# A change to a kernel

A Trainium2 kernel in Tile. Each change is traced through the code before it is run; then its result is given, and at the end why.

## The inputs

From the reference program:

~~~python
kernel_name = 'mk_perceiver_d2_seqx_r4_71cb23'
~~~

The reference program's inputs, by name, type and shape:

~~~text
x: float32 [2, 256, 256]
ctx_512: float32 [2, 4096, 128]
L0_xattn_Wq: float32 [256, 256]
L0_xattn_Wkv: float32 [512, 128]
L0_xattn_Wo: float32 [256, 256]
L0_attn_conv_w: float32 [256, 1, 4]
L0_attn_conv_b: float32 [256]
L0_attn_A: float32 [256, 16]
L0_attn_Bp_w: float32 [16, 256]
L0_attn_Bp_b: float32 [16]
L0_attn_Cp_w: float32 [16, 256]
L0_attn_Cp_b: float32 [16]
L0_attn_D: float32 [256]
L0_attn_gate_w: float32 [256, 256]
L0_attn_gate_b: float32 [256]
L0_attn_out_w: float32 [256, 256]
L0_attn_out_b: float32 [256]
L0_attn_ln_g: float32 [256]
L0_attn_ln_b: float32 [256]
L0_ffn_w_freq_real: float32 [256, 256]
L0_ffn_w_freq_imag: float32 [256, 256]
L0_ffn_bias: float32 [256]
L1_xattn_Wq: float32 [256, 256]
L1_xattn_bq: float32 [256]
L1_xattn_Wk: float32 [128, 256]
L1_xattn_bk: float32 [256]
L1_xattn_Wv: float32 [128, 256]
L1_xattn_bv: float32 [256]
L1_attn_wq: float32 [256, 256]
L1_attn_bq: float32 [256]
L1_attn_wk: float32 [256, 256]
L1_attn_bk: float32 [256]
L1_attn_wv: float32 [256, 256]
L1_attn_bv: float32 [256]
L1_attn_wo: float32 [256, 256]
L1_attn_bo: float32 [256]
L1_ffn_W1: float32 [8, 1024, 256]
L1_ffn_W2: float32 [8, 256, 1024]
L1_ffn_Wr: float32 [8, 256]
~~~

## The kernel

This version passes the check below. Parts that the changes do not touch are left out, as marked.

~~~python
import math
from contextlib import ExitStack
from itertools import chain
import concourse.bass as bass
import concourse.tile as tile
from concourse import mybir
from concourse.masks import make_identity
F32 = mybir.dt.float32
AF = mybir.ActivationFunctionType
ALU = mybir.AluOpType
AX = mybir.AxisListType
P = 128
B, NQ, D = 2, 256, 256
NT = B * NQ // P
NC, CD = 4096, 128
H, DH = 16, 16
NG = 4
VW = DH + 1
NS = 16
E, FF = 8, 1024
NF = FF // P
TOP_Q = min(NQ, max(1, int(math.log(NQ))))
TOP_E = 2
EPS = 1e-5
BOUND = 1e30
LOWEST = -3.0e38
ORDER = "".join(
# ... lines 28 to 40 left out
def perceiver(tc: tile.TileContext, d: dict, out: bass.AP):
    with ExitStack() as ctx:
        again = layers(ctx, tc, d, out, general=False)
    with tc.If(again > 0):
        with ExitStack() as ctx:
            layers(ctx, tc, d, out, general=True)
def layers(ctx: ExitStack, tc: tile.TileContext, d: dict, out: bass.AP, general: bool):
    nc = tc.nc
    pool = lambda name, bufs: tc.tile_pool(name=name, bufs=bufs)
    const = ctx.enter_context(pool("const", 1))
    acts = ctx.enter_context(pool("acts", 1))
    small = ctx.enter_context(pool("small", 4))
    big = ctx.enter_context(pool("big", 1))
    first_banks = ExitStack()
    psum = lambda name, bufs: first_banks.enter_context(
        tc.tile_pool(name=name, bufs=bufs, space=bass.MemoryType.PSUM)
    )
    pools = {"": psum("ps0", 8)}
    def bank(name):
        return pools[""].tile([P, 512], F32, tag="bank", name=name)
    def large(tag, name):
        return big.tile([P, 4096], F32, tag=tag, name=name)
    def banks(name):
        return pools["pairs"].tile([P, 2, 512], F32, tag="banks", name=name)
    ident = const.tile([P, P], F32, tag="ident", name="ident")
    make_identity(nc, ident)
    negm = const.tile([P, 2, 4, 32], F32, tag="negm", name="negm")
    nc.gpsimd.memset(negm, 0.0)
    def load(name, shape, src, eng=None):
        t = const.tile(shape, F32, tag=name, name=name)
        (eng or nc.sync).dma_start(out=t, in_=src)
        return t
    def load_w(name, eng=None):
        src = d[name]
        k, n = src.shape
        return load(name, [P, k // P, n], src.rearrange("(c p) n -> p c n", p=P), eng)
    x = const.tile([P, NT, D], F32, tag="x", name="x")
    ctxT = [large(f"ctx{b}", f"ctxT{b}") for b in range(B)]
    def load_x(b):
        nc.sync.dma_start(
            out=x[:, 2 * b : 2 * b + 2, :], in_=d["x"][b * NQ : (b + 1) * NQ].rearrange("(t p) e -> p t e", p=P)
        )
    def load_ctxT(b, c, eng):
        s = slice(c * NC // 4, (c + 1) * NC // 4)
        eng.dma_start(out=ctxT[b][:, s], in_=d["ctxT"][b, :, s])
    load_x(0)
    wk0 = load_w("l0_wk", nc.scalar)
    load_ctxT(0, 0, nc.sync)
    wq0 = const.tile([P, 2, NG * P], F32, tag="l0_wq", name="l0_wq")
# ... lines 90 to 92 left out
    for c in range(1, 4):
        load_ctxT(0, c, nc.sync)
    nc.sync.dma_start(out=wq0[:, :, P:], in_=wq_src[:, :, P:])
    load_x(1)
    one0 = const.tile([P, 1], F32, tag="one0", name="one0")
    nc.gpsimd.memset(one0, 0.0)
    for j in range(4):
        nc.gpsimd.memset(one0[32 * j : 32 * j + 1, :], 1.0)
    cols = const.tile([P, 2, d["cols"].shape[1]], F32, tag="cols", name="cols")
    wo0, bcw, gate_w, out_w, x1_wq, x1_wkT, x1_wv, a1_wq, a1_wk, a1_wv, a1_wo, wr = (
        const.tile([P, d[n].shape[0] // P, d[n].shape[1]], F32, tag=n, name=n)
# ... lines 104 to 108 left out
    bcb = const.tile([P, 2 * NS], F32, tag="l0_bcb", name="l0_bcb")
    nrow = d["rows"].shape[0]
    rows = const.tile([P, nrow, D], F32, tag="rows", name="rows")
    a1_qb = const.tile([P, NG], F32, tag="a1_qb", name="a1_qb")
    a1_kb = const.tile([P, NG], F32, tag="a1_kb", name="a1_kb")
    def late(t, *src):
        def load(behind):
            nc.gpsimd.tensor_copy(t[:, 0, :1] if len(t.shape) == 3 else t[:, :1], behind)
            for o, i in src:
                nc.gpsimd.dma_start(out=o, in_=i)
        return load
    def ctxT1(c):
        o = ctxT[1][:, c * NC // 4 : (c + 1) * NC // 4]
        return late(o, (o, d["ctxT"][1, :, c * NC // 4 : (c + 1) * NC // 4]))
    LATE = [ctxT1(c) for c in range(4)] + [
# ... lines 124 to 141 left out
        def __init__(self, engine):
            self.engine = engine
        def __getattr__(self, name):
            def call(*args, **kw):
                i = getattr(self.engine, name)(*args, **kw)
                return tc.keep_in_program_order(i) if in_order[0] else i
            return call
    te, ve, se = Engine(nc.tensor), Engine(nc.vector), Engine(nc.scalar)
    def rstd_of(mv):
        n = mv.shape[1]
        r = small.tile([P, n], F32, tag="rstd", name="rstd")
        ve.tensor_scalar_add(r, mv[:, :, 1], EPS)
        ve.reciprocal(r, r)
        yield
        se.activation(r, r, AF.Sqrt)
        yield
        return r
    def rstd_by_vector(mv):
        n = mv.shape[1]
        v = small.tile([P, n], F32, tag="rstd", name="var")
        r = small.tile([P, n], F32, tag="rstd", name="rstd")
        t = small.tile([P, n], F32, tag="rstd", name="rt")
# ... lines 164 to 167 left out
        for _ in range(4):
# ... lines 169 to 173 left out
    def normalised(src, dst, rstd_of=rstd_of):
        n = src.shape[1]
        st = small.tile([P, n, 6], F32, tag="bnst", name="bnst")
        mv = small.tile([P, n, 2], F32, tag="bnmv", name="bnmv")
        for t in range(n):
            ve.bn_stats(st[:, t, :], src[:, t, :])
            ve.bn_aggr(mv[:, t, :], st[:, t, :])
            yield
        r = yield from rstd_of(mv)
        for t in range(n):
            ve.tensor_scalar(
                dst[:, t, :], src[:, t, :], mv[:, t, 0:1], r[:, t : t + 1], ALU.subtract, ALU.mult
            )
            yield
    def turned(src, dst, ps):
        for c in range(2):
            for t in range(2):
                te.transpose(
                    ps[:, c * NQ + t * P : c * NQ + (t + 1) * P], src[:, t, c * P : (c + 1) * P], ident
                )
        yield
        se.copy(dst.rearrange("p c n -> p (c n)"), ps)
        yield
    XN = lambda b: acts.tile([P, 2, D], F32, tag=f"xn{b}", name=f"xn{b}")
    XNT = lambda b: acts.tile([P, 2, NQ], F32, tag=f"xnT{b}", name=f"xnT{b}")
    def of(b):
        return x[:, 2 * b : 2 * b + 2, :]
    def project(ps, w, cs, src):
        for c in range(2):
            te.matmul(ps, lhsT=w[:, c, cs], rhs=src[:, c, :], start=(c == 0), stop=(c == 1))
    def project_rows(ps, src, t, w):
        for c in range(2):
            te.matmul(
                ps, lhsT=src[:, c, t * P : (t + 1) * P], rhs=w[:, c, :], start=(c == 0), stop=(c == 1)
            )
    def lowest_of(m, negm):
        for qt in range(2):
            ve.tensor_scalar_mul(negm[:, qt, :, 0], m(qt), -1.0)
    def lower(q, negm, ps):
        for qt in range(2):
            te.transpose(
                ps[:, qt * P : (qt + 1) * P], negm[:, qt, :, :].rearrange("p j r -> p (j r)"), ident
            )
        yield
        ve.tensor_tensor(q, q, ps[:, :NQ], ALU.add)
        yield
    def add_rows(b, src, w, bank):
        srcT = XNT(b)
        yield from turned(src, srcT, bank("ps_tr"))
        ps = bank("ps_wo")
        for t in range(2):
            project_rows(ps[:, t * D : (t + 1) * D], srcT, t, w)
            yield
        ve.tensor_tensor(of(b), of(b), ps.rearrange("p (t e) -> p t e", t=2), ALU.add)
        yield
    NB = 2 * E - 1
    ALWAYS = E + 4
    DIRECT = 3
    STORED = ALWAYS - 2
    route = ctx.enter_context(pool("route", 1))
    above = route.tile([P, P], F32, tag="above", name="above")
    ones = route.tile([P, P], F32, tag="ones", name="ones")
    first_slot = route.tile([P, E], F32, tag="first_slot", name="first_slot")
    rank = route.tile([P, E], F32, tag="rank", name="rank")
    further = route.tile([P, E - 1], F32, tag="further", name="further")
    dram = ctx.enter_context(tc.tile_pool(name="dram", bufs=1, space=bass.MemoryType.DRAM))
    x_slots = dram.tile([NB * P, D], F32, tag="x_slots", name="x_slots")
    y_slots = dram.tile([STORED * P, D], F32, tag="y_slots", name="y_slots")
    def route_constants(zeros):
        nc.gpsimd.memset(above, 1.0)
        nc.gpsimd.affine_select(
            out=above, in_=above, pattern=[[1, P]], compare_op=ALU.is_gt, fill=0.0, base=0, channel_multiplier=-1
        )
        nc.gpsimd.memset(ones, 1.0)
        for t, step, base in ((first_slot, P, 0), (rank, -1, E), (further, 1, 0)):
            nc.gpsimd.iota(
                t, pattern=[[step, t.shape[1]]], base=base, channel_multiplier=0, allow_small_or_imprecise_dtypes=True
            )
        nc.gpsimd.memset(zeros, 0.0)
        for k in range(NB):
            nc.gpsimd.dma_start(out=x_slots[k * P : (k + 1) * P, :], in_=zeros)
    spectral = const.tile([P, 2, D], F32, tag="l0_wk", name="spectral")
    decay = const.tile([P, 2, NS], F32, tag="decay", name="decay")
    sp, U, STATE = {}, {}, {}
    def spectral_loads():
        m = large("K0", "sp").rearrange("p (i c n) -> p i c n", i=8, c=2)
        for i, name in enumerate(("wr", "wi", "cos", "sin", "ncos", "reT", "nimT")):
            sp[name] = m[:, i, :, :]
            if i < 4:
                nc.sync.dma_start(out=sp[name], in_=d["l0_" + name].rearrange("(c p) n -> p c n", p=P))
    def spectral_matrix(bank):
        def product(terms, dst, scale):
            ps = bank("ps_f")
            for i in range(2):
                for n, (l, r) in enumerate(terms):
                    for c in range(2):
                        te.matmul(
                            ps[:, i * D : (i + 1) * D], lhsT=l[:, c, i * P : (i + 1) * P], rhs=r[:, c, :],
                            start=(n == 0 and c == 0), stop=(n == len(terms) - 1 and c == 1),
                        )
                    yield
            se.mul(dst.rearrange("p i n -> p (i n)"), ps, scale)
            yield
# ... lines 277 to 283 left out
    qk_b = const.tile([P, 4], F32, tag="qk_b", name="qk_b")
    def context_maps(bank):
        ps = bank("ps_wqT")
# ... lines 287 to 294 left out
        ps = bank("ps_maps")
# ... lines 296 to 315 left out
    def state_prologue(b, bank):
# ... lines 317 to 319 left out
        xnT = XNT(b)
        yield from turned(xn, xnT, bank("ps_tr"))
        yield
        main = large("P", "states") if b else big.tile([P, 4368], F32, tag="V0", name="states")
# ... lines 324 to 353 left out
        if b == 0:
            minus = small.tile([P, 2, 2], F32, tag="minus", name="minus")
# ... lines 356 to 380 left out
        ps = bank("ps_ut")
# ... lines 382 to 397 left out
    def state_loop(b, bank, by_vector):
# ... lines 399 to 401 left out
        IN = {}
        def weighted(n):
            for t in range(2):
                se.mul(a["ub"][n % 2][:, t, :], ut[:, t, :], bcT[:, t, n : n + 1])
        def into(n):
            IN[n] = bank("ps_in")
            for t in range(2):
                for c in range(2):
                    te.transpose(
                        IN[n][:, c * NQ + t * P : c * NQ + (t + 1) * P],
                        a["ub"][n % 2][:, t, c * P : (c + 1) * P], ident,
                    )
        def scan(n):
            for c in range(2):
                ve.tensor_tensor_scan(
                    a["h"][n % 3][:, c, :], decay[:, c, n : n + 1].to_broadcast([P, NQ]),
                    IN[n][:, c * NQ : (c + 1) * NQ], 0.0, ALU.mult, ALU.add,
                )
# ... lines 420 to 435 left out
        def summed(n):
            if by_vector < 2:
                te.matmul(yps[:, :D], lhsT=ident, rhs=a["hc"][n % 2], start=(n == 0), stop=(n == NS - 1))
# ... lines 439 to 468 left out
    def state_epilogue(b, bank):
# ... lines 470 to 475 left out
        ps = bank("ps_y0")
# ... lines 477 to 490 left out
        st = small.tile([P, 2, 6], F32, tag="bnst", name="bnst")
        mv = small.tile([P, 2, 2], F32, tag="bnmv", name="bnmv")
        ps = bank("ps_z")
# ... lines 494 to 516 left out
        xnT = XNT(b)
# ... lines 518 to 520 left out
        ps = bank("ps_s")
# ... lines 522 to 527 left out
    def context_rows(b):
        nat[b] = large("K0" if b else "Q", f"nat{b}").rearrange("p (k c) -> p k c", c=CD)
        nc.sync.dma_start(out=nat[b], in_=d["ctx"][b].rearrange("(k p) c -> p k c", p=P))
    def context_scores(b, bank):
        xn = XN(b)
        yield from normalised(of(b), xn)
        xnT = XNT(b)
        yield from turned(xn, xnT, bank("ps_tr"))
        qk = XN(b)[:, 0, :]
        ps = bank("ps_qk")
# ... lines 538 to 542 left out
        qb = small.tile([P, 2], F32, tag="qb", name="qb")
        ps = bank("ps_qb")
# ... lines 545 to 554 left out
        rec = small.tile([P, 2], F32, tag="rec", name="rec")
        X1[b] = pr, rec
        exps = []
        def scores(t):
            p = pr[t]
            mp = small.tile([P, NC // 512], F32, tag="mp1", name="mp1")
            for c in range(NC // 512):
                ps = bank("ps_s1")
                s = slice(c * 512, (c + 1) * 512)
                te.matmul(ps, lhsT=qk[:, t * P : (t + 1) * P], rhs=ctxT[b][:, s], start=True, stop=True)
                yield
                ve.tensor_scalar(p[:, s], ps, 1.0, None, ALU.mult, ALU.max, accum_out=mp[:, c : c + 1])
                yield
                if c % 2 and exps:
                    exps.pop(0)()
                    yield
            m = small.tile([P, 1], F32, tag="m1", name="m1")
            ve.reduce_max(m, mp, axis=AX.X)
            ve.tensor_add(m, m, qb[:, t : t + 1])
            nb = small.tile([P, 1], F32, tag="nb", name="nb")
            ve.tensor_sub(nb, qb[:, t : t + 1], m)
            parts = small.tile([P, 4], F32, tag="rsp", name="rsp")
            for c in range(4):
                s = slice(c * NC // 4, (c + 1) * NC // 4)
                exps.append(
                    lambda s=s, c=c: se.activation(p[:, s], p[:, s], AF.Exp, bias=nb, accum_out=parts[:, c : c + 1])
                )
            return parts
# ... lines 583 to 592 left out
    def context_sums(b, bank):
        pr, rec = X1[b]
        ve.tensor_tensor(of(b), of(b), rows[:, X1_BV, :].unsqueeze(1).to_broadcast([P, 2, D]), ALU.add)
        av = bank("av1")
        waiting = None
        def weigh(k2, pT):
            for c in range(2):
                k = 2 * k2 + c
                te.matmul(
                    av[:, :NQ], lhsT=nat[b][:, k, :], rhs=pT[:, c, :], start=(k == 0), stop=(k == NC // P - 1)
                )
# ... lines 604 to 626 left out
        ps = bank("ps_o1")
# ... lines 628 to 639 left out
    def self_attention(b, bank):
        xn = XN(b)
        yield from normalised(of(b), xn)
        xnT = XNT(b)
        yield from turned(xn, xnT, bank("ps_tr"))
        exps = large("P" if b else "K1", "aexps")
        rest = big.tile([P, 4368], F32, tag="V0" if b else "V1", name="arest")
        QT = [rest[:, g * NQ : (g + 1) * NQ] for g in range(NG)]
        KT = [rest[:, (NG + g) * NQ : (NG + g + 1) * NQ] for g in range(NG)]
        sums = [rest[:, (2 * NG + g) * NQ : (2 * NG + g + 1) * NQ] for g in range(NG)]
        at = 3 * NG * NQ
# ... lines 651 to 668 left out
        ps = bank("ps_av")
# ... lines 670 to 680 left out
        def first(g, j0):
            ps = [bank("ps_am") for _ in range(2)]
            def half(qt):
                for jj in range(2):
                    r = slice(32 * (j0 + jj), 32 * (j0 + jj) + 32)
                    te.matmul(
                        ps[jj][:, qt * NQ : (qt + 1) * NQ], lhsT=QT[g][r, qt * P : (qt + 1) * P], rhs=KT[g][r, :],
                        start=True, stop=True,
                    )
            def done():
                for jj in range(2):
                    ve.reduce_max(
                        m[:, :, 4 * g + j0 + jj], ps[jj].rearrange("p (q k) -> p q k", q=2), axis=AX.X
                    )
                    yield
            return half, done
        def second(g, j0, p):
            sc = [bank("asc") for _ in range(2)]
            def half(kc):
                for jj in range(2):
                    r = slice(32 * (j0 + jj), 32 * (j0 + jj) + 32)
                    te.matmul(
                        sc[jj][:, kc * NQ : (kc + 1) * NQ], lhsT=KT[g][r, kc * P : (kc + 1) * P], rhs=QT[g][r, :],
                        start=True, stop=True,
                    )
            def done():
                for jj in range(2):
                    se.activation(p[:, j0 + jj, :], sc[jj], AF.Exp)
                    yield
            return half, done
        def weigh(g, p):
            av = bank("aav")
            for kc in range(2):
                for j in range(4):
                    te.matmul(
                        av[32 * j : 32 * j + 32, :NQ],
                        lhsT=vt[:, kc, (4 * g + j) * VW : (4 * g + j) * VW + 32],
                        rhs=p[:, j, kc * NQ : (kc + 1) * NQ],
                        start=(kc == 0),
                        stop=(kc == 1),
                    )
            yield
            ve.tensor_copy(sums[g], av[:, :NQ])
            yield
        pe = lambda g: exps[:, g % 2 * 2048 : (g % 2 + 1) * 2048].rearrange("p (j n) -> p j n", j=4)
        mask = small.tile([P, 2, H], F32, tag="mask", name="mask")
        o_all = acts.tile([P, 2, D], F32, tag=f"O{b}", name="aO")
        tail = small.tile([H, 8], F32, tag="lowest", name="lowest")
        nc.gpsimd.memset(tail, LOWEST)
        def choice():
# ... lines 731 to 738 left out
            top = small.tile([H, 8], F32, tag="top", name="top")
# ... lines 740 to 751 left out
        def chosen(g):
# ... lines 753 to 757 left out
            f = small.tile([P, 2, 4], F32, tag="af", name="af")
# ... lines 759 to 767 left out
        for n in range(NG + 3):
# ... lines 769 to 787 left out
            if one_pass:
                lowest_of(lambda qt: m[:, qt, 4 * n : 4 * n + 4], neg)
                yield
            if 0 <= n - 3:
                yield from weigh(n - 3, pe(n - 3))
            if n == NG:
                ve.tensor_tensor(of(b), of(b), rows[:, A1_BO, :].unsqueeze(1).to_broadcast([P, 2, D]), ALU.add)
                yield
            if n == NG + 1:
                yield from chosen(0)
                yield
            if n == NG + 2:
                for g in range(1, NG):
                    yield from chosen(g)
                    yield
        for _ in choosing:
            yield
        yield from add_rows(b, o_all, a1_wo, bank)
    O = [acts.tile([P, 2, D], F32, tag=f"O{b}", name=f"O{b}") for b in range(B)]
# ... lines 807 to 809 left out
    QT = [qk[:, g * NT * P : (g + 1) * NT * P] for g in range(NG)]
    KCS = [qk[:, (NG + i) * 512 : (NG + i + 1) * 512] for i in range(4)]
    head = large("V1", "head")
    if not general:
        KCS += [head[:, 2048 + i * 512 : 2048 + (i + 1) * 512] for i in range(4)]
    XNS = {}
    def normal(b):
        if b:
            xn, xnT = XN(1), XNT(0)
        else:
            xn = head[:, : 2 * D].rearrange("p (t e) -> p t e", t=2)
            xnT = head[:, 2 * D : 4 * D].rearrange("p (c n) -> p c n", c=2)
        for _ in normalised(of(b), xn, rstd_by_vector if b else rstd_of):
            yield
        ps = bank("ps_tr")
        for c in range(2):
            for t in range(2):
                te.transpose(ps[:, c * NQ + t * P : c * NQ + (t + 1) * P], xn[:, t, c * P : (c + 1) * P], ident)
        ve.tensor_copy(xnT.rearrange("p c n -> p (c n)"), ps)
        XNS[b] = xnT
    def queries(g, b):
        ps = bank("ps_q")
        project(ps[:, :NQ], wq0, slice(g * P, (g + 1) * P), XNS[b])
        ve.tensor_scalar_mul(QT[g][:, b * NQ : (b + 1) * NQ], ps[:, :NQ], DH**-0.5)
    groups = [(b, g) for b in range(B) for g in range(NG)]
    NK = NC // P
    STEPS = NK // 2
    HW = 8 * VW
    chunks = NC // 512
    SEEN = 256
    VT, KC, AV = {}, {}, {}
    KB = [large(f"K{i}", f"KB{i}") for i in range(3)]
    wkc = one.tile([P, H * DH], F32, tag="wkc", name="wkc")
    def blank(i, first=0):
        for c in range(first, NC, 1024):
            n = min(1024, NC - c)
            nc.gpsimd.tensor_copy(KB[i][:, c : c + n], one0.to_broadcast([P, n]))
    def keys(h2, c, copy):
        b, half = divmod(h2, 2)
        ps = bank("ps_k")
        te.matmul(
            ps, lhsT=wkc[:, half * P : (half + 1) * P], rhs=ctxT[b][:, c * 512 : (c + 1) * 512],
            start=True, stop=True,
        )
        KC[h2, c] = KCS[c if h2 == 0 and not general else (h2 * chunks + c) % 4]
        copy(KC[h2, c], ps)
    def place(G, c):
        kc = KC[G // 2, c]
        for j in range(4):
            at = 64 * (G % 2) + 16 * j
            nc.sync.dma_start(
                out=KB[G % 3][32 * j + 1 : 32 * j + 1 + DH, c * 512 : (c + 1) * 512], in_=kc[at : at + DH, :]
            )
    def values_of(h2, k4, copy):
        b, half = divmod(h2, 2)
        if k4 == 0:
            vt = big.tile([P, NK * HW + 16], F32, tag=f"V{half}", name="V")
            nc.gpsimd.memset(vt[:, NK * HW :], 0.0)
            nc.gpsimd.memset(vt[:, : NK * HW].rearrange("p (k r) -> p k r", r=VW)[:, :, DH], 1.0)
            VT[h2] = vt
        ps = bank("ps_v")
        for c in range(4):
            k = (4 * k4 + c) * P
            te.matmul(
                ps[:, c * P : (c + 1) * P],
                lhsT=ctxT[b][:, k : k + P],
                rhs=wv0[:, 0, half * P : (half + 1) * P],
                start=True,
                stop=True,
            )
        copy(
            VT[h2][:, 4 * k4 * HW : 4 * (k4 + 1) * HW].rearrange("p (k r) -> p k r", r=VW)[:, :, :DH],
            ps.rearrange("p (k r) -> p k r", r=DH),
        )
    def greatest(G):
        b, g = groups[G]
        m = None
        for k in range(0, NC if general else SEEN, SEEN):
            two = [banks("ps_1") for _ in range(2)]
            for qt in range(2):
                for j in range(4):
                    r = slice(32 * j, 32 * j + 32)
                    te.matmul(
                        two[j // 2][:, j % 2, qt * SEEN : (qt + 1) * SEEN],
                        lhsT=QT[g][r, (2 * b + qt) * P : (2 * b + qt + 1) * P],
                        rhs=KB[G % 3][r, k : k + SEEN],
                        start=True,
                        stop=True,
                    )
            mp = small.tile([P, 4, 2], F32, tag="mp", name="mp")
            for i in range(2):
                ve.reduce_max(
                    mp[:, 2 * i : 2 * i + 2, :], two[i].rearrange("p j (q n) -> p j q n", q=2), axis=AX.X
                )
            if m is not None:
                ve.tensor_tensor(mp, mp, m, ALU.max)
            m = mp
            yield
        lowest_of(lambda qt: m[:, :, qt], negm)
        yield
        for _ in lower(QT[g][:, b * NQ : (b + 1) * NQ], negm, bank("ps_negm")):
            pass
    def scores(n, p):
        G, kp = divmod(n, STEPS)
        b, g = groups[G]
        two = [banks("ps_2") for _ in range(2)]
        for c in range(2):
            k = (2 * kp + c) * P
            for j in range(4):
                r = slice(32 * j, 32 * j + 32)
                te.matmul(
                    two[j // 2][:, j % 2, c * NQ : (c + 1) * NQ],
                    lhsT=KB[G % 3][r, k : k + P],
                    rhs=QT[g][r, b * NQ : (b + 1) * NQ],
                    start=True,
                    stop=True,
                )
        for k in range(2):
            se.activation(p[:, 2 * k : 2 * k + 2, :], two[k], AF.Exp)
    def weigh(n, p):
        G, kp = divmod(n, STEPS)
        b, g = groups[G]
        vt = VT[2 * b + g // 2]
        if kp == 0:
            AV[G] = pools["sums"].tile([P, 512], F32, tag="av", name="av")
        for c in range(2):
            for j in range(4):
                at = (2 * kp + c) * HW + (4 * (g % 2) + j) * VW
                te.matmul(
                    AV[G][32 * j : 32 * j + 32, :NQ],
                    lhsT=vt[:, at : at + 32],
                    rhs=p[:, j, c * NQ : (c + 1) * NQ],
                    start=(kp == 0 and c == 0),
                    stop=(kp == STEPS - 1 and c == 1),
                )
        if kp == STEPS - 1:
            av = AV[G]
            AV[G] = XNT(1)[:, 0, :] if G % 2 else one.tile([P, NQ], F32, tag="av", name="av")
            ve.tensor_copy(AV[G], av[:, :NQ])
    def finished(G):
        b, g = groups[G]
        ps = bank("ps_o")
        for qt in range(2):
            te.transpose(ps[:, qt * P : (qt + 1) * P], AV[G][:, qt * P : (qt + 1) * P], ident)
        o = ps[:, : 2 * P].rearrange("p (q j r) -> p q j r", q=2, r=32)[:, :, :, :VW]
        if not general:
            two = XN(0)[:, :, : 8 * VW].rearrange("p i (q j r) -> p i q j r", q=2, r=VW)
            whole, o, same = o, two[:, 0], two[:, 1]
            ve.tensor_scalar(o, whole, BOUND, -BOUND, ALU.min, ALU.max)
            ve.tensor_tensor(same, o, whole, ALU.is_equal)
            ve.tensor_reduce(bounded[:, G : G + 1], same, axis=AX.XYZ, op=ALU.min)
        f = small.tile([P, 2, 4], F32, tag="af", name="f")
        ve.reciprocal(f, o[:, :, :, DH])
        ve.tensor_tensor(
            O[b][:, :, 4 * DH * g : 4 * DH * (g + 1)].rearrange("p q (j r) -> p q j r", r=DH),
            o[:, :, :, :DH],
            f.unsqueeze(3).to_broadcast([P, 2, 4, DH]),
            ALU.mult,
        )
    NM = STEPS * len(groups)
    exps = large("P", "exps")
    P_OF = lambda n: exps[:, n % 2 * 2048 : (n % 2 + 1) * 2048].rearrange("p (j n) -> p j n", j=4)
    bounded = const.tile([P, len(groups)], F32, tag="bounded", name="bounded")
    made = {}
    def at(n, *what):
        made.setdefault(n, []).append(what)
    def run(steps):
        for _ in steps:
            pass
    def first_keys():
        ps = bank("ps_k")
        te.matmul(ps, lhsT=wk0[:, 0, :P], rhs=ctxT[0][:, :512], start=True, stop=True)
        se.copy(
            wkc.rearrange("p (h r) -> p h r", r=DH),
            wk0[:, 0, :].rearrange("p (h r) -> p h r", r=32)[:, :, 1 : 1 + DH],
        )
        se.activation(KB[0][:, :512], ps, AF.Identity, bias=one0)
    def steady_banks():
        pools[""] = psum("ps1", 1)
        pools["pairs"] = psum("ps2", 3)
        pools["sums"] = psum("psa", 1)
    blank(0, 512)
    if general:
        first_banks.close()
        steady_banks()
# ... lines 995 to 997 left out
        first_keys()
        blank(1)
        blank(2)
        for b in range(B):
            run(normal(b))
            for g in range(NG):
                queries(g, b)
        for G in range(len(groups)):
            if G % 2 == 0:
                for c in range(chunks):
                    keys(G // 2, c, ve.tensor_copy)
                    for k in range(2):
                        if (G, c, k) != (0, 0, 0):
                            place(G + k, c)
                for k4 in range(NK // 4):
                    values_of(G // 2, k4, ve.tensor_copy)
            run(greatest(G))
            for n in range(G * STEPS, (G + 1) * STEPS):
                scores(n, P_OF(n))
# ... lines 1017 to 1019 left out
    else:
        for c in range(4, chunks):
            at(c - 4, keys, 0, c, ve.tensor_copy)
            at(c - 4, place, 0, c)
            at(c - 3, values_of, 0, c, ve.tensor_copy)
        for c in range(chunks):
            at(2 + c, place, 1, c)
        for h2 in range(1, B * 2):
            for c in range(chunks):
                n = STEPS * (2 * h2 - 1) + 2 * c
                at(n, keys, h2, c, ve.tensor_copy)
                at(n, place, 2 * h2, c)
                at(n + 1, place, 2 * h2 + 1, c)
                n += 1 if h2 == 1 else 2 - STEPS
                at(n, values_of, h2, c, ve.tensor_copy)
        for g in range(1, NG):
            at(2 * g + 4, queries, g, 0)
        at(40, lambda: run(normal(1)))
        for g in range(NG):
            at(44 + 2 * g, queries, g, 1)
        for i, f in enumerate(LATE):
            at(20 + i, lambda f=f, i=i: f(P_OF(20 + i)[:, 3, :1]))
        at(50, route_constants, O[1][:, 0, :])
        at(NM - STEPS - 4, spectral_loads)
        in_order[0] = True
        first_keys()
        keys(0, 0, se.copy)
        run(normal(0))
        keys(0, 1, se.copy)
        place(0, 1)
        values_of(0, 0, se.copy)
        blank(1)
        blank(2)
        queries(0, 0)
        values_of(0, 1, se.copy)
        first_banks.close()
        steady_banks()
        nxt = greatest(0)
        next(nxt)
        for c in (2, 3):
            keys(0, c, se.copy)
            place(0, c)
        next(nxt)
        for c in (2, 3):
            values_of(0, c, se.copy)
        run(nxt)
        for n in range(NM):
            G, i = divmod(n, STEPS)
# ... lines 1068 to 1072 left out
            if i == 3 and G:
                finished(G - 1)
            if i == 9 and G + 1 < len(groups):
                nxt = greatest(G + 1)
            if i >= 9 and G + 1 < len(groups):
                next(nxt, None)
        weigh(NM - 1, P_OF(NM - 1))
        finished(len(groups) - 1)
        in_order[0] = False
    first_banks.close()
    post = ctx.enter_context(tc.tile_pool(name="post", bufs=8, space=bass.MemoryType.PSUM))
    def bank(name):
        return post.tile([P, 512], F32, tag="s", name=name)
    HOMES = ("ctx0", "ctx1", "Q", "K0", "K2", "K1", "V1")
    weights = []
    def experts(e):
        w = large(HOMES[len(weights) % len(HOMES)], "w")
        w1 = w[:, : 2 * FF].rearrange("p (c f) -> p c f", c=2)
        w2 = w[:, 2 * FF :].rearrange("p (c o) -> p c o", c=NF)
        if isinstance(e, int):
            s1, s2 = d["moe_w1"][e], d["moe_w2"][e]
        else:
            s1 = d["moe_w1"][bass.ds(e, 1)].rearrange("o k f -> (o k) f")
            s2 = d["moe_w2"][bass.ds(e, 1)].rearrange("o k f -> (o k) f")
        nc.sync.dma_start(out=w1, in_=s1.rearrange("(c p) f -> p c f", p=P))
        nc.sync.dma_start(out=w2, in_=s2.rearrange("(c p) o -> p c o", p=P))
        weights.append((w1, w2))
    LOADED = len(HOMES)
    xn5 = const.tile([P, NT, D], F32, tag="l0_wq", name="xn5")
    count = const.tile([P, P], F32, tag="l0_wv", name="count")
    nc.gpsimd.iota(count, pattern=[[1, P]], base=1, channel_multiplier=0, allow_small_or_imprecise_dtypes=True)
    logits = const.tile([P, NT, E], F32, tag="logits", name="logits")
    def router(b, bank):
        yield from normalised(of(b), xn5[:, 2 * b : 2 * b + 2, :])
        xnT = XNT(b)
        yield from turned(xn5[:, 2 * b : 2 * b + 2, :], xnT, bank("ps_tr"))
        ps = bank("ps_r")
        for t in range(2):
            project_rows(ps[:, t * E : (t + 1) * E], xnT, t, wr)
        yield
        ve.tensor_copy(logits[:, 2 * b : 2 * b + 2, :], ps[:, : 2 * E].rearrange("p (t e) -> p t e", e=E))
        yield
    def later(*what):
        for f, *at in what:
            f(*at)
        yield
# ... lines 1119 to 1135 left out
        for _ in streams[which]:
# ... lines 1137 to 1143 left out
    with pool("ffn", 1) as one:
        gathered = large("P", "gathered")
        room = big.tile([P, 4368], F32, tag="V0", name="room")
        warm = small.tile([P, 1], F32, tag="warm", name="warm")
        nc.scalar.activation(warm, xn5[:, NT - 1, :1], AF.Exp, scale=0.0)
        picked = one.tile([P, NT + 1, E], F32, tag="picked", name="picked")
        nc.vector.memset(picked[:, NT, :], 0.0)
        def at_work(n):
            ps = bank("ps_work")
            for _ in range(n):
                te.matmul(ps[:, :D], lhsT=ident, rhs=rows[:, LN_G, :], start=True, stop=True)
# ... lines 1155 to 1157 left out
        best = one.tile([P, TOP_E, NT], F32, tag="best", name="best")
        sel = one.tile([P, TOP_E, NT, E], F32, tag="sel", name="sel")
        rest = one.tile([P, NT, E], F32, tag="rest", name="rest")
        f = one.tile([P, NT], F32, tag="fr", name="fr")
# ... lines 1162 to 1173 left out
        ps = bank("ps_n")
# ... lines 1175 to 1186 left out
        def turn_to(k, ps):
            xT[k] = room[:, 2816 + k % 3 * D : 2816 + (k % 3 + 1) * D].rearrange("p (c n) -> p c n", c=2)
            nc.vector.tensor_copy(xT[k], ps[:, : 2 * P].rearrange("p (c n) -> p c n", c=2))
        number = one.tile([P, NT, E], F32, tag="number", name="number")
        nc.vector.scalar_tensor_tensor(number, pos, 1.0, picked[:, :NT, :], ALU.add, ALU.mult)
        def direct(k):
            S = gathered[:, 2048 + k * 512 : 2048 + (k + 1) * 512].rearrange("p (t n) -> p t n", t=NT)
            for t in range(NT):
                nc.vector.tensor_single_scalar(S[:, t, :], count, number[:, t, k : k + 1], ALU.is_equal)
            ps = bank("ps_xs")
            for c in range(2):
                for t in range(NT):
                    te.matmul(
                        ps[:, c * P : (c + 1) * P], lhsT=xn5[:, t, c * P : (c + 1) * P], rhs=S[:, t, :],
                        start=(t == 0), stop=(t == NT - 1),
                    )
            turn_to(k, ps)
        direct(0)
        in_order[0] = False
        more = one.tile([P, E], F32, tag="more", name="more")
# ... lines 1207 to 1209 left out
        upto = one.tile([P, E], F32, tag="upto", name="upto")
        nc.vector.tensor_tensor_scan(upto, ones[:, :E], more, 0.0, ALU.mult, ALU.add)
        away = one.tile([P, E], F32, tag="away", name="away")
# ... lines 1213 to 1215 left out
        slot = one.tile([P, NT, E], F32, tag="slot", name="slot")
# ... lines 1217 to 1219 left out
        two = one.tile([P, TOP_E, NT, E], F32, tag="two", name="two")
        nc.vector.tensor_tensor(two, sel, slot.unsqueeze(1).to_broadcast([P, TOP_E, NT, E]), ALU.mult)
        both = one.tile([P, TOP_E, NT], F32, tag="both", name="both")
        nc.vector.reduce_sum(both, two, axis=AX.X)
        at = one.tile([P, TOP_E, NT], mybir.dt.int32, tag="at", name="at")
# ... lines 1225 to 1237 left out
        before = one.tile([P, E - 1, E], F32, tag="before", name="before")
# ... lines 1239 to 1244 left out
        who = one.tile([P, E - 1], F32, tag="who", name="who")
        nc.vector.reduce_sum(who, before, axis=AX.X)
        unbounded = const.tile([P, 1], mybir.dt.int32, tag="unbounded", name="unbounded")
        def again():
            return nc.values_load(unbounded[0:1, :], min_val=0, max_val=P + E)
        if not general:
            few = small.tile([P, 2], F32, tag="few", name="few")
# ... lines 1252 to 1257 left out
        whoi = one.tile([P, E - 1], mybir.dt.int32, tag="whoi", name="whoi")
        nc.vector.tensor_scalar_min(whoi, who, float(E - 1))
        mx = best[:, 0, :]
        pe = one.tile([P, NT, E], F32, tag="pe", name="pe")
        nc.vector.tensor_tensor(pe, lg, mx.unsqueeze(2).to_broadcast([P, NT, E]), ALU.subtract)
        nc.scalar.activation(pe, pe, AF.Exp)
        share = one.tile([P, TOP_E, NT], F32, tag="share", name="share")
# ... lines 1265 to 1267 left out
        sm = small.tile([P, NT], F32, tag="rsm", name="rsm")
        nc.vector.reduce_sum(sm, pe, axis=AX.X)
        nc.vector.reciprocal(sm, sm)
        nc.vector.tensor_mul(share, share, sm.unsqueeze(1).to_broadcast([P, TOP_E, NT]))
        rs = small.tile([P, NT], F32, tag="rs2", name="rs2")
# ... lines 1273 to 1275 left out
        known = one.tile([P, TOP_E, NT], mybir.dt.int32, tag="known", name="known")
        nc.vector.tensor_scalar_min(known, both, float(STORED * P - 1))
        kept = one.tile([P, TOP_E, NT], F32, tag="kept", name="kept")
        nc.vector.scalar_tensor_tensor(kept, both, float(STORED * P), share, ALU.is_lt, ALU.mult)
        def fetch(k):
            xs[k] = room[:, 2048 + k % 3 * D : 2048 + (k % 3 + 1) * D]
            nc.scalar.dma_start(out=xs[k], in_=x_slots[k * P : (k + 1) * P, :])
        def turn(k):
            ps = bank("ps_xs")
            for c in range(2):
                nc.tensor.transpose(ps[:, c * P : (c + 1) * P], xs[k][:, c * P : (c + 1) * P], ident)
            turn_to(k, ps)
# ... lines 1288 to 1301 left out
        Y, SHARES = {}, {}
# ... lines 1303 to 1315 left out
        def shares(k):
            m = [gathered[:, 2048 + i * 512 : 2048 + (i + 1) * 512].rearrange("p (t n) -> p t n", t=NT) for i in range(2)]
            rel = small.tile([P, TOP_E, NT], F32, tag="rel", name="rel")
# ... lines 1319 to 1330 left out
        def combine(ks):
            ps = [bank("ps_c") for _ in range(NT)]
            for k in ks:
                for t in range(NT):
                    nc.tensor.matmul(
                        ps[t][:, :D], lhsT=SHARES[k][:, t * P : (t + 1) * P], rhs=Y[k],
                        start=(k == ks[0]), stop=(k == ks[-1]),
                    )
            for t in range(NT):
                ve.tensor_tensor(x[:, t, :], x[:, t, :], ps[t][:, :D], ALU.add)
        def collect(i, t):
            row = gathered[:, (i * NT + t) * D : (i * NT + t + 1) * D]
            nc.gpsimd.indirect_dma_start(
                out=row, out_offset=None, in_=y_slots,
                in_offset=bass.IndirectOffsetOnAxis(ap=known[:, i, t : t + 1], axis=0),
            )
            def added():
                ve.scalar_tensor_tensor(x[:, t, :], row, kept[:, i, t : t + 1], x[:, t, :], ALU.mult, ALU.add)
            return added
        def expert_of(k):
            return nc.values_load(
                whoi[0:1, k - E : k - E + 1], engines=[mybir.EngineType.SP], min_val=0, max_val=E - 1
            )
        def blocks(k0, k1, behind):
            for k in range(max(k0, DIRECT), min(k0 + 4, k1)):
                fetch(k)
# ... lines 1357 to 1368 left out
        def next_weights(k):
            e = k + LOADED
            if e < ALWAYS:
                experts(e if e < E else expert_of(e))
            if k == STORED - 3:
                shares(STORED)
                shares(STORED + 1)
            if k == STORED - 1:
                rows_of.extend(collect(i, t) for i in range(TOP_E) for t in range(NT))
        def write():
            for t in range(NT):
                (nc.scalar if t % 2 else nc.sync).dma_start(out=out[t * P : (t + 1) * P, :], in_=x[:, t, :])
# ... lines 1381 to 1393 left out
        def add_up(k):
            shares(k)
            combine((k,))
        blocks(ALWAYS, NB, add_up)
        write()
def _laid_out(i):
    import numpy as np
    f = np.float32
    T = lambda a: np.ascontiguousarray(np.asarray(a).T)
    def quadrants(wT):
        w = np.asarray(wT).reshape(-1, H, DH)
        o = np.zeros((w.shape[0], H, 32), f)
        o[:, :, 1 : 1 + DH] = w
        return o.reshape(w.shape[0], H * 32)
    def quadrant_columns(v, first):
        o = np.zeros((NG, 4, 32), f)
        o[:, :, 0] = first
        o[:, :, 1 : 1 + DH] = np.asarray(v).reshape(NG, 4, DH)
        return np.ascontiguousarray(o.reshape(NG, P).T)
    one0 = np.zeros((4, 32, 1), f)
# ... lines 1414 to 1467 left out
def kernel(**inputs):
# ... lines 1469 to 1473 left out
    for name, a in _laid_out(inputs).items():
        a = np.ascontiguousarray(a)
        arrays[f"in_{name}"] = a
        aps[name] = nc.dram_tensor(f"in_{name}", a.shape, mybir.dt.from_np(a.dtype), kind="ExternalInput").ap()
    out = nc.dram_tensor("out_x", (B * NQ, D), F32, kind="ExternalOutput").ap()
# ... lines 1479 to 1483 left out
~~~

## The check

Each version is built for the chip and then run in the instruction-level simulator with its race detector on. The run must end, and the outputs must be finite and agree with the reference within bounds. A version can fail by a data race, a semaphore race, a deadlock, NaN or inf, wrong values, a read of memory that it has not written, or a refusal by the build. The simulator fills memory that was never written with NaN and refuses most reads of bytes that still belong to an earlier tile. Tile gives a tile its slot at its first write; tiles of one tag take their slots in the order in which the code first writes them, while other ready work may be reordered; a deadlock over slots is found when the kernel is built. The race detector takes semaphore waits and drains, with what follows from them, as order. Queue order serves between TensorE's matmuls and transposes, except in the row-tile case below; on another engine it does not order a compute instruction's write after an earlier compute instruction's read, whatever the distance. It also counts as data races, when nothing orders them, two engines on one PSUM bank and 32-partition quadrant, reads included; two matmuls from different row tiles of one tiling mode into one bank and quadrant; and two Pool instructions in which different Q7 cores both read or both write the same 16 partitions, the cores being counted from each operand's start partition. A wait on an engine's compute instruction covers its earlier compute instructions. Most reads of SBUF or PSUM bytes last written under another tensor's name are refused, padding included.

## Change 1, to the kernel above

~~~diff
--- before.py
+++ after.py
@@ -55,13 +55,15 @@
     psum = lambda name, bufs: first_banks.enter_context(
         tc.tile_pool(name=name, bufs=bufs, space=bass.MemoryType.PSUM)
     )
-    pools = {"": psum("ps0", 8)}
+    ps2, ps1, psa = psum("ps2", 3), psum("ps1", 1), psum("psa", 1)
     def bank(name):
-        return pools[""].tile([P, 512], F32, tag="bank", name=name)
+        return ps1.tile([P, 512], F32, tag="bank", name=name)
+    def sums_bank(name):
+        return psa.tile([P, 512], F32, tag="av", name=name)
     def large(tag, name):
         return big.tile([P, 4096], F32, tag=tag, name=name)
     def banks(name):
-        return pools["pairs"].tile([P, 2, 512], F32, tag="banks", name=name)
+        return ps2.tile([P, 2, 512], F32, tag="banks", name=name)
     ident = const.tile([P, P], F32, tag="ident", name="ident")
     make_identity(nc, ident)
     negm = const.tile([P, 2, 4, 32], F32, tag="negm", name="negm")
@@ -80,18 +82,18 @@
         nc.sync.dma_start(
             out=x[:, 2 * b : 2 * b + 2, :], in_=d["x"][b * NQ : (b + 1) * NQ].rearrange("(t p) e -> p t e", p=P)
         )
-    def load_ctxT(b, c, eng):
-        s = slice(c * NC // 4, (c + 1) * NC // 4)
+    def load_ctxT(b, s, eng):
         eng.dma_start(out=ctxT[b][:, s], in_=d["ctxT"][b, :, s])
     load_x(0)
     wk0 = load_w("l0_wk", nc.scalar)
-    load_ctxT(0, 0, nc.sync)
+    for c in range(2):
+        load_ctxT(0, slice(c * 512, (c + 1) * 512), nc.sync)
     wq0 = const.tile([P, 2, NG * P], F32, tag="l0_wq", name="l0_wq")
     wq_src = d["l0_wq"].rearrange("(c p) n -> p c n", p=P)
     nc.scalar.dma_start(out=wq0[:, :, :P], in_=wq_src[:, :, :P])
     wv0 = load_w("l0_wv", nc.scalar)
     for c in range(1, 4):
-        load_ctxT(0, c, nc.sync)
+        load_ctxT(0, slice(c * 1024, (c + 1) * 1024), nc.sync)
     nc.sync.dma_start(out=wq0[:, :, P:], in_=wq_src[:, :, P:])
     load_x(1)
     one0 = const.tile([P, 1], F32, tag="one0", name="one0")
@@ -811,7 +813,7 @@
     KCS = [qk[:, (NG + i) * 512 : (NG + i + 1) * 512] for i in range(4)]
     head = large("V1", "head")
     if not general:
-        KCS += [head[:, 2048 + i * 512 : 2048 + (i + 1) * 512] for i in range(4)]
+        KCS = [head[:, 2048 + i * 512 : 2048 + (i + 1) * 512] for i in range(4)] + KCS
     XNS = {}
     def normal(b):
         if b:
@@ -819,14 +821,16 @@
         else:
             xn = head[:, : 2 * D].rearrange("p (t e) -> p t e", t=2)
             xnT = head[:, 2 * D : 4 * D].rearrange("p (c n) -> p c n", c=2)
+        XNS[b] = xnT
         for _ in normalised(of(b), xn, rstd_by_vector if b else rstd_of):
             yield
         ps = bank("ps_tr")
         for c in range(2):
             for t in range(2):
                 te.transpose(ps[:, c * NQ + t * P : c * NQ + (t + 1) * P], xn[:, t, c * P : (c + 1) * P], ident)
+        yield
         ve.tensor_copy(xnT.rearrange("p c n -> p (c n)"), ps)
-        XNS[b] = xnT
+        yield
     def queries(g, b):
         ps = bank("ps_q")
         project(ps[:, :NQ], wq0, slice(g * P, (g + 1) * P), XNS[b])
@@ -836,7 +840,7 @@
     STEPS = NK // 2
     HW = 8 * VW
     chunks = NC // 512
-    SEEN = 256
+    SEEN = P
     VT, KC, AV = {}, {}, {}
     KB = [large(f"K{i}", f"KB{i}") for i in range(3)]
     wkc = one.tile([P, H * DH], F32, tag="wkc", name="wkc")
@@ -844,15 +848,19 @@
         for c in range(first, NC, 1024):
             n = min(1024, NC - c)
             nc.gpsimd.tensor_copy(KB[i][:, c : c + n], one0.to_broadcast([P, n]))
-    def keys(h2, c, copy):
+    def keys(h2, c, copy, n=1):
         b, half = divmod(h2, 2)
-        ps = bank("ps_k")
-        te.matmul(
-            ps, lhsT=wkc[:, half * P : (half + 1) * P], rhs=ctxT[b][:, c * 512 : (c + 1) * 512],
-            start=True, stop=True,
-        )
-        KC[h2, c] = KCS[c if h2 == 0 and not general else (h2 * chunks + c) % 4]
-        copy(KC[h2, c], ps)
+        ps = bank("ps_k") if n == 1 else banks("ps_k")
+        for i in range(n):
+            te.matmul(
+                ps if n == 1 else ps[:, i, :], lhsT=wkc[:, half * P : (half + 1) * P],
+                rhs=ctxT[b][:, (c + i) * 512 : (c + i + 1) * 512], start=True, stop=True,
+            )
+            KC[h2, c + i] = KCS[c + i if h2 == 0 and not general else -4 + (h2 * chunks + c + i) % 4]
+        if n == 1:
+            copy(KC[h2, c], ps)
+        else:
+            copy(head[:, 2048 + c * 512 : 2048 + (c + n) * 512], ps.rearrange("p i n -> p (i n)"))
     def place(G, c):
         kc = KC[G // 2, c]
         for j in range(4):
@@ -860,26 +868,27 @@
             nc.sync.dma_start(
                 out=KB[G % 3][32 * j + 1 : 32 * j + 1 + DH, c * 512 : (c + 1) * 512], in_=kc[at : at + DH, :]
             )
-    def values_of(h2, k4, copy):
+    def values_of(h2, k4, copy, n=1):
         b, half = divmod(h2, 2)
         if k4 == 0:
             vt = big.tile([P, NK * HW + 16], F32, tag=f"V{half}", name="V")
             nc.gpsimd.memset(vt[:, NK * HW :], 0.0)
             nc.gpsimd.memset(vt[:, : NK * HW].rearrange("p (k r) -> p k r", r=VW)[:, :, DH], 1.0)
             VT[h2] = vt
-        ps = bank("ps_v")
-        for c in range(4):
+        ps = bank("ps_v") if n == 1 else banks("ps_v")
+        flat = ps if n == 1 else ps.rearrange("p i n -> p (i n)")
+        for c in range(4 * n):
             k = (4 * k4 + c) * P
             te.matmul(
-                ps[:, c * P : (c + 1) * P],
+                flat[:, c * P : (c + 1) * P],
                 lhsT=ctxT[b][:, k : k + P],
                 rhs=wv0[:, 0, half * P : (half + 1) * P],
                 start=True,
                 stop=True,
             )
         copy(
-            VT[h2][:, 4 * k4 * HW : 4 * (k4 + 1) * HW].rearrange("p (k r) -> p k r", r=VW)[:, :, :DH],
-            ps.rearrange("p (k r) -> p k r", r=DH),
+            VT[h2][:, 4 * k4 * HW : 4 * (k4 + n) * HW].rearrange("p (k r) -> p k r", r=VW)[:, :, :DH],
+            flat.rearrange("p (k r) -> p k r", r=DH),
         )
     def greatest(G):
         b, g = groups[G]
@@ -899,7 +908,8 @@
             mp = small.tile([P, 4, 2], F32, tag="mp", name="mp")
             for i in range(2):
                 ve.reduce_max(
-                    mp[:, 2 * i : 2 * i + 2, :], two[i].rearrange("p j (q n) -> p j q n", q=2), axis=AX.X
+                    mp[:, 2 * i : 2 * i + 2, :],
+                    two[i][:, :, : 2 * SEEN].rearrange("p j (q n) -> p j q n", q=2), axis=AX.X,
                 )
             if m is not None:
                 ve.tensor_tensor(mp, mp, m, ALU.max)
@@ -908,7 +918,7 @@
         lowest_of(lambda qt: m[:, :, qt], negm)
         yield
         for _ in lower(QT[g][:, b * NQ : (b + 1) * NQ], negm, bank("ps_negm")):
-            pass
+            yield
     def scores(n, p):
         G, kp = divmod(n, STEPS)
         b, g = groups[G]
@@ -931,7 +941,7 @@
         b, g = groups[G]
         vt = VT[2 * b + g // 2]
         if kp == 0:
-            AV[G] = pools["sums"].tile([P, 512], F32, tag="av", name="av")
+            AV[G] = sums_bank("av")
         for c in range(2):
             for j in range(4):
                 at = (2 * kp + c) * HW + (4 * (g % 2) + j) * VW
@@ -976,25 +986,24 @@
     def run(steps):
         for _ in steps:
             pass
-    def first_keys():
-        ps = bank("ps_k")
-        te.matmul(ps, lhsT=wk0[:, 0, :P], rhs=ctxT[0][:, :512], start=True, stop=True)
+    def compact_keys():
         se.copy(
             wkc.rearrange("p (h r) -> p h r", r=DH),
             wk0[:, 0, :].rearrange("p (h r) -> p h r", r=32)[:, :, 1 : 1 + DH],
         )
-        se.activation(KB[0][:, :512], ps, AF.Identity, bias=one0)
-    def steady_banks():
-        pools[""] = psum("ps1", 1)
-        pools["pairs"] = psum("ps2", 3)
-        pools["sums"] = psum("psa", 1)
-    blank(0, 512)
+    def first_keys():
+        ps = banks("ps_k")
+        for c in range(2):
+            te.matmul(
+                ps[:, c, :], lhsT=wk0[:, 0, :P], rhs=ctxT[0][:, c * 512 : (c + 1) * 512], start=True, stop=True
+            )
+        se.activation(KB[0][:, :1024], ps.rearrange("p c n -> p (c n)"), AF.Identity, bias=one0)
+    blank(0, 1024)
     if general:
-        first_banks.close()
-        steady_banks()
         for f in LATE:
             f(x[:, 0, :1])
         route_constants(O[1][:, 0, :])
+        compact_keys()
         first_keys()
         blank(1)
         blank(2)
@@ -1007,7 +1016,7 @@
                 for c in range(chunks):
                     keys(G // 2, c, ve.tensor_copy)
                     for k in range(2):
-                        if (G, c, k) != (0, 0, 0):
+                        if G + k or c > 1:
                             place(G + k, c)
                 for k4 in range(NK // 4):
                     values_of(G // 2, k4, ve.tensor_copy)
@@ -1019,9 +1028,9 @@
         spectral_loads()
     else:
         for c in range(4, chunks):
-            at(c - 4, keys, 0, c, ve.tensor_copy)
-            at(c - 4, place, 0, c)
-            at(c - 3, values_of, 0, c, ve.tensor_copy)
+            at(2 * c - 8, keys, 0, c, ve.tensor_copy)
+            at(2 * c - 8, place, 0, c)
+            at(2 * c - 7, values_of, 0, c, ve.tensor_copy)
         for c in range(chunks):
             at(2 + c, place, 1, c)
         for h2 in range(1, B * 2):
@@ -1032,37 +1041,39 @@
                 at(n + 1, place, 2 * h2 + 1, c)
                 n += 1 if h2 == 1 else 2 - STEPS
                 at(n, values_of, h2, c, ve.tensor_copy)
-        for g in range(1, NG):
-            at(2 * g + 4, queries, g, 0)
-        at(40, lambda: run(normal(1)))
-        for g in range(NG):
-            at(44 + 2 * g, queries, g, 1)
         for i, f in enumerate(LATE):
             at(20 + i, lambda f=f, i=i: f(P_OF(20 + i)[:, 3, :1]))
         at(50, route_constants, O[1][:, 0, :])
         at(NM - STEPS - 4, spectral_loads)
+        behind = {4 * g + 2: lambda g=g: queries(g, 0) for g in range(1, NG)}
+        behind.update({2 * g + 45: lambda g=g: queries(g, 1) for g in range(NG)})
         in_order[0] = True
+        nc.scalar.activation(bounded[:, :1], one0, AF.Sqrt)
+        ps = sums_bank("ps_warm")
+        for _ in range(8):
+            te.matmul(ps[:, :P], lhsT=ident, rhs=ident, start=True, stop=True)
+        compact_keys()
+        nxt = normal(0)
+        for _ in range(4):
+            next(nxt)
         first_keys()
-        keys(0, 0, se.copy)
-        run(normal(0))
-        keys(0, 1, se.copy)
-        place(0, 1)
-        values_of(0, 0, se.copy)
+        values_of(0, 0, se.copy, 2)
+        for _ in range(3):
+            next(nxt)
+        nc.gpsimd.tensor_copy(KB[1][:, :1], head[:, :1])
         blank(1)
         blank(2)
+        keys(0, 2, se.copy, 2)
+        for c in (2, 3):
+            place(0, c)
+        run(nxt)
         queries(0, 0)
-        values_of(0, 1, se.copy)
-        first_banks.close()
-        steady_banks()
+        keys(0, 0, se.copy, 2)
         nxt = greatest(0)
         next(nxt)
-        for c in (2, 3):
-            keys(0, c, se.copy)
-            place(0, c)
-        next(nxt)
-        for c in (2, 3):
-            values_of(0, c, se.copy)
+        values_of(0, 2, se.copy, 2)
         run(nxt)
+        other = normal(1)
         for n in range(NM):
             G, i = divmod(n, STEPS)
             scores(n, P_OF(n))
@@ -1070,12 +1081,18 @@
                 f(*what)
             if n:
                 weigh(n - 1, P_OF(n - 1))
+            if n in behind:
+                behind[n]()
+            if n >= 20:
+                next(other, None)
             if i == 3 and G:
                 finished(G - 1)
             if i == 9 and G + 1 < len(groups):
                 nxt = greatest(G + 1)
             if i >= 9 and G + 1 < len(groups):
                 next(nxt, None)
+                if i == 11:
+                    run(nxt)
         weigh(NM - 1, P_OF(NM - 1))
         finished(len(groups) - 1)
         in_order[0] = False
~~~

### Trace

1. The diff, in order.
 - PSUM pools: the early 8-bank pool goes. `ps2` (3 x two banks), `ps1` (1 bank) and `psa` (1 bank) exist from the start. `bank()` has tag "bank" with one slot.
 - `load_ctxT` takes a slice, and chunk 0 comes as two 512-column loads.
 - `KCS` for the fast pass becomes the four `head` chunks followed by the four `qk` chunks.
 - `normal`: `XNS[b]` is set early, with a yield between the transposes and the copy out of `ps_tr`, and one after the copy.
 - `SEEN` goes from 256 to 128, and the `greatest` reduce is sliced to `2 * SEEN`.
 - `keys` and `values_of` take `n`, using a pair of banks for n=2.
 - `greatest` now yields inside `lower`.
 - `first_keys` covers 1024 columns; `compact_keys` is split out; `steady_banks` is removed.
 - Schedule: `keys(0, c)` every second step; `behind` dict for queries; `other = normal(1)` advanced once per step from n=20; a warm Sqrt into `bounded`; eight warm matmuls in `psa`; a new prologue order; `run(nxt)` at i=11.

2. PSUM total: 3 x 2 + 1 + 1 = 8 banks, the whole of a partition's PSUM. The `post` pool opens after `first_banks.close()`. This fits.

3. Input loads: slices 0:512, 512:1024, then 1024:2048, 2048:3072 and 3072:4096 cover all 4096 columns of `ctxT[0]`. Nothing is left unwritten.

4. Does `KC` name what the copy writes? `keys(0, 2, se.copy, 2)` sets `KC[0,2]`, `KC[0,3]` to `KCS[2]`, `KCS[3]`, which are `head[:, 3072:3584]` and `head[:, 3584:4096]`. The copy writes `head[:, 2048 + 1024 : 2048 + 2048]`, the same bytes. `keys(0, 0, ..., 2)` fills 2048:3072. For c=4..7 the `qk` chunks are used, and for h2>=1 the index `-4 + ...%4` picks the `qk` chunks too. With `general`, four entries make -4..-1 the same four. Closed.

5. `KB[0]`: `first_keys` writes columns 0:1024, `blank(0, 1024)` the rest, and `place(0, 2)`, `place(0, 3)` fill chunks 2 and 3. Chunks 4, 5, 6, 7 are placed at n=0, 2, 4, 6, and scores first need them at kp=8, 10, 12, 14. `place(1, c)` at n=2+c reads `KC[0,c]`: c=7 is made at n=6 and read at n=9. `greatest(0)` reads only columns 0:128. Closed.

6. `values_of(0, 0, ..., 2)`: c=0..7 gives k=0..896, eight pieces of 128 in 1024 columns. The destination is `0 : 8*136` = 1088 = 64 x 17, against 1024/16 = 64. `values_of(0, 2, ..., 2)` does k=1024..1920. c=4..7 follow at n=1, 3, 5, 7, before weigh at kp=8, 10, 12, 14. Closed.

7. `greatest` with SEEN=128: each j has its own bank (`two[j // 2][:, j % 2]`), so row tiles do not share one; the Trainium skill's PSUM page says that different row tiles cannot access the same bank at the same time. Both qt pieces are written, 0:256, and the reduce reads exactly `: 2 * SEEN`. Only written columns are read.

8. Warm instructions: Sqrt of `one0` (0 or 1) is finite, and `bounded[:, 0:1]` is later overwritten by `finished(0)`. `ps_warm` takes the `psa` slot; its matmuls span full K, and AV[0]'s matmuls span full K as well, so no different row tiles meet.

9. Prologue use of the single bank. `normal(0)` yields: 2 for stats, 2 in `rstd_of`, 2 for the scaling, then one after the transposes. Four nexts reach past the Sqrt; three more reach the yield behind the transposes. Until `run(nxt)`, only `keys(0, 2, se.copy, 2)` and DMAs run, and that call uses `banks`. The copy of `ps_tr` therefore comes before `queries(0, 0)` asks for the bank. The `KB[1][:, :1]` copy reads `head[:, :1]`, already written by the scaling. Closed.

10. `lower` across yields in the loop: i=9 does maxima, i=10 `lowest_of`, i=11 the transposes into `ps_negm`, and then `run(nxt)` finishes in the same step. No other `bank()` call intervenes. Closed.

11. `normal(1)` in the loop: is another `bank()` tile written while `ps_tr` waits for its copy? With R yields inside `rstd_by_vector`, the transposes come on next number 5+R, at n=24+R, and `ve.tensor_copy(xnT..., ps)` on the following next, at n=25+R. Inside step n=25+R the order is `scores`, then `f(*what)` for the scheduled work, then `weigh`, then `next(other, None)`. So scheduled work at n=25+R precedes the copy.

12. Scheduled work for h2=1: `n = 16 + 2c` gives `keys` at 16, 18, ..., 30, and `values_of` at 17, 19, ..., 31. Every step from 16 to 31 calls `bank()` with n=1. For h2=2, `values_of` runs at 34, 36, ..., 48. Only 32, 33 and then odd steps such as 35 and 37 are free.

13. Consequence where 25+R is a busy step. `te.matmul` for `ps_k` or `ps_v` needs the only "bank" slot, held by `ps_tr` until its copy. That copy is a later VectorE instruction than `copy(KC[h2, c], ps)`, which waits on the blocked matmul. Both go through `ve` with `in_order[0]` True, hence `tc.keep_in_program_order(i)`. VectorE cannot move the `ps_tr` copy ahead. This is a cycle: slot to copy of `ps_tr`, to copy of `ps_k`, to matmul, to slot.

14. How large is R? The body of `rstd_by_vector` is partly left out: four lines before `for _ in range(4)`, five from it to the function's end, the last of which would be the return. R up to 6 puts the copy at n=25 to 31, all busy. Escape needs R=7, 8 or some larger even number. One yield per loop trip plus one or two others gives 5 or 6; no yield in the loop gives fewer. R=8 would need two yields in each four-line trip. The count cannot be settled from the printed lines, but most small counts meet step 13.

15. Are queries for b=1 late enough? They start at n=45, before that step's next; 25 nexts have run, so the copy is done for R up to 19. `greatest(4)` starts at n=57. `XNT(0)` and `XN(1)` have no other printed user in the loop up to there. `head` is last read at n=14 (`queries(3, 0)`), and the V1 tile replaces it at n=17. These close.

16. Weighing: addresses, counts and PSUM space agree everywhere. The one exposed place is the new yield in `normal` between writing `ps_tr` and copying it, with one slot and a `bank()` user in each step 16 to 31. For the likely yield counts the build should find a cycle over the "bank" slot. If the hidden count lands the pair on free steps (for example n=32 and 33), the version would pass, with that same access as its riskiest. The forecast is a deadlock.

Verdict before the run: it deadlocks (chance of passing: 27 in 100).

### Result

The version deadlocked.

~~~text
DeadlockException: Deadlock detected!
Tile V_1293 (needed by I-1294, InstMemset from kernel.py::875) is waiting for a slot of tag 'V0' of pool 'big' (bufs=1); all of that tag's slots are held by V_179.
Tile sp_3259 (needed by I-3260, InstDMACopy from kernel.py::265) is waiting for a slot of tag 'K0' of pool 'big' (bufs=1); all of that tag's slots are held by KB0_145.
Tile w_5720 (needed by I-5721, InstDMACopy from kernel.py::1114) is waiting for a slot of tag 'ctx0' of pool 'big' (bufs=1); all of that tag's slots are held by ctxT0_84.
Tile nat0_4480 (needed by I-4481, InstDMACopy from kernel.py::532) is waiting for a slot of tag 'Q' of pool 'big' (bufs=1); all of that tag's slots are held by qk_143.
Tile count_3692 (needed by I-3693, InstIota from kernel.py::1120) is waiting for a slot of tag 'l0_wv' of pool 'const' (bufs=1); all of that tag's slots are held by l0_wv_93.
Tile V_2187 (needed by I-2188, InstMemset from kernel.py::875) is waiting for a slot of tag 'V1' of pool 'big' (bufs=1); all of that tag's slots are held by V_731.
Tile w_5723 (needed by I-5724, InstDMACopy from kernel.py::1114) is waiting for a slot of tag 'ctx1' of pool 'big' (bufs=1); all of that tag's slots are held by ctxT1_85.
Tile ps_k_1184 (needed by I-1185, InstMatmult from kernel.py::148) is waiting for a slot of tag 'bank' of pool 'ps1' (bufs=1); all of that tag's slots are held by ps_tr_1167.
If the tiles on a line above must be live at the same time, raise bufs= for their tag or give some of them another tag.
  line 1496, in kernel: with tile.TileContext(nc) as tc:
~~~

## Trying a fix

Steps 11 to 13 found it. `ps_k_1184` waits for the one "bank" slot, held by `ps_tr_1167`, whose copy the new yield put after the next `keys`. The 12 numbers after the four transposes fit one `scores`. A repair must keep transposes and copy of `normal(1)` in one step.

~~~diff
--- before.py
+++ after.py
@@ -829,5 +829,6 @@
             for t in range(2):
                 te.transpose(ps[:, c * NQ + t * P : c * NQ + (t + 1) * P], xn[:, t, c * P : (c + 1) * P], ident)
-        yield
+        if not b:
+            yield
         ve.tensor_copy(xnT.rearrange("p c n -> p (c n)"), ps)
         yield
~~~

For `b` of 1 the four transposes and the copy now come in one `next(other, None)`, so no scheduled `bank()` write stands between them, whatever the left-out yield count. For `b` of 0 the prologue keeps its seven nexts, with only `banks` users before `run(nxt)`. `ps_negm` is drained within step 11 of each group. No tile or bank is added. The remaining risk is a later fault that the deadlock hid. Chance of passing: 88 in 100.

The patched version passed the check.

The run confirms that keeping the transposes and copy of `normal(1)` in one step cures the fault; the patched version was not run on a chip. It gives up that one yield for `b` of 1.

"only `banks` users before `run(nxt)`" is false: a Pool copy, `blank(1)`, `blank(2)` and DMAs stand there too. "within step 11 of each group" is also false: the last group starts no `greatest`. "A repair must keep transposes and copy of `normal(1)` in one step" is too strict: as step 16 says, the pair may also fall on two steps with no request for the bank between them.

## Why change 1 failed

Tile frees a slot only after the last use of the tile in it, and `tc.keep_in_program_order(i)` holds VectorE's instructions in the order of the code. A copy that frees a one-slot bank must therefore not stand, in VectorE's order, behind an instruction that waits for the next tile of that bank. Before the change, `at(40, lambda: run(normal(1)))` went straight through, with no yield between the transposes and the copy.

On a chip. The build stops while the instructions are being ordered, so no program exists and nothing reaches a chip.

The trace in hindsight. The forecast was right, for the true cause; steps 11 to 13 decided it. Step 9 is false in "only `keys(0, 2, se.copy, 2)` and DMAs run": the Pool copy into `KB[1]`, `blank(1)` and `blank(2)` run there too, none taking the bank. Step 12's "odd steps such as 35 and 37 are free" is true only of work before the step's `next(other, None)`: at n=35, i is 3, and `finished(1)` calls `bank("ps_o")` after that step's `next(other, None)`.

Step 14 rested on the left-out body of `rstd_by_vector`. Its "R=8 would need two yields in each four-line trip" is a guess, since one yield in each of four trips and four elsewhere also make 8. The result shows that a `keys` call was blocked, not `values_of`. With h2=1 `keys` runs on even n, so by step 11's count R was 1, 3 or 5. With 1 or 3 the transposes come at n=25 or 27, where `greatest(2)` issues instructions after them; the 12 numbers leave no room for these, so R was 5.

To carry over. When a generator that fills a one-slot PSUM tile gains a yield before the copy that frees it, list every request for that slot issued between the two resumptions, and check whether program order on the copying engine puts the freeing copy behind a blocked one.
